# A change to a kernel

A Trainium2 kernel in raw Bass. Each change is traced through the code before it is run; then its result is given, and at the end why.

## The inputs

From the reference program:

~~~python
kernel_name = 'mk_adaln_d4_jaxref_r8_5e1dcc'
~~~

The reference program's inputs, by name, type and shape:

~~~text
L0_attn_hidden_states: float32 [4, 512, 256]
L0_attn_conv_w: float32 [8192, 1, 4]
L0_attn_w_qkv: float32 [256, 8192]
L0_attn_w_z: float32 [256, 4096]
L0_attn_w_b: float32 [256, 32]
L0_attn_w_a: float32 [256, 32]
L0_attn_w_out: float32 [4096, 256]
L0_attn_dt_bias: float32 [32]
L0_attn_A_log: float32 [32]
L0_attn_norm_w: float32 [128]
L0_ffn_gate_w: float32 [16, 256]
L0_ffn_w1: bfloat16 [16, 176, 256]
L0_ffn_w2: bfloat16 [16, 256, 176]
L0_ffn_w3: bfloat16 [16, 176, 256]
L0_ffn_sw1: bfloat16 [352, 256]
L0_ffn_sw2: bfloat16 [256, 352]
L0_ffn_sw3: bfloat16 [352, 256]
L0_c: float32 [4, 256]
L0_wmod: float32 [256, 1536]
L1_attn_wq: float32 [256, 3072]
L1_attn_wkv_a: float32 [256, 128]
L1_attn_kv_norm_w: float32 [64]
L1_attn_wkv_b: float32 [64, 4096]
L1_attn_wo: float32 [2048, 256]
L1_ffn_wq_gate: int32 [704, 256]
L1_ffn_s_gate: float32 [704]
L1_ffn_wq_up: int32 [704, 256]
L1_ffn_s_up: float32 [704]
L1_ffn_wq_down: int32 [256, 704]
L1_ffn_s_down: float32 [256]
L1_c: float32 [4, 256]
L1_wmod: float32 [256, 1536]
L2_attn_Wq_w: float32 [256, 256]
L2_attn_Wq_b: float32 [256]
L2_attn_Wo_w: float32 [256, 256]
L2_attn_Wo_b: float32 [256]
L2_attn_rms_w: float32 [256]
L2_ffn_select_weight: float32 [8, 256, 8]
L2_ffn_select_mean_diff: float32 [8, 256]
L2_ffn_imp_center: float32 [8]
L2_ffn_imp_slope: float32 [8]
L2_ffn_lora_update: float32 [8, 256, 8]
L2_ffn_lora_degen: float32 [8, 256, 8]
L2_ffn_bias_w: float32 [8, 256]
L2_ffn_debias_w: float32 [8, 256]
L2_c: float32 [4, 256]
L2_wmod: float32 [256, 1536]
L3_attn_Wq: float32 [256, 256]
L3_attn_Wk: float32 [256, 256]
L3_attn_Wv: float32 [256, 256]
L3_attn_Wo: float32 [256, 256]
L3_ffn_W1: float32 [1024, 256]
L3_ffn_W2: float32 [256, 1024]
L3_ffn_W3: float32 [1024, 256]
L3_c: float32 [4, 256]
L3_wmod: float32 [256, 1536]
~~~

## The kernel

This version passes the check below. Parts that the changes do not touch are left out, as marked.

~~~python
from contextlib import ExitStack
import numpy as np
import concourse.bass as bass
from concourse import mybir
ALU = mybir.AluOpType
ACT = mybir.ActivationFunctionType
AX_X = mybir.AxisListType.X
F32 = mybir.dt.float32
BF16 = mybir.dt.bfloat16
I32 = mybir.dt.int32
P = 128
NB, S, D = 4, 512, 256
LAYERS = 4
NC = S // P
KD = D // P
HALF = P // 2
NEG = -1.0e30
KH, RPH, DH = 16, 2, 128
# ... lines 19 to 30 left out
def after(eng, sem, count):
    if count > 0:
        eng.wait_ge(sem, count)
# ... lines 34 to 37 left out
class Phase:
    def __init__(self, nc, name):
        self.nc, self.name, self.ctx = nc, name, ExitStack()
        self.sems = []
    def __enter__(self):
        return self
    def sb(self, name, shape, dt=F32):
        return self.ctx.enter_context(self.nc.sbuf_tensor(f"{self.name}_{name}", shape, dt))
    def sem(self, name):
        s = self.ctx.enter_context(self.nc.semaphore(f"{self.name}_{name}"))
        self.sems.append(s)
        return s
    def clear(self):
        ids = sorted(s.num for s in self.sems)
        start = ids[0]
        for a, b in zip(ids, ids[1:] + [None]):
            if b != a + 1:
                self.nc.gpsimd.sem_clear(range(start, a + 1))
                start = b
        self.nc.all_engine_barrier()
    def __exit__(self, *e):
        return self.ctx.__exit__(*e)
class Core:
    def __init__(self, nc, ctx, dram):
        self.nc, self.dram = nc, dram
        sb = lambda n, s, dt=F32: ctx.enter_context(nc.sbuf_tensor(n, s, dt))
# ... lines 64 to 70 stand in the diff
        self.gt = sb("mask_gt", [P, P])
        self.neglt = sb("mask_neglt", [P, P])
        self.causal = sb("mask_causal", [P, P])
        self.blockneg = sb("mask_block", [P, P])
        self.hmask = sb("head_mask", [P, P // DK2])
        self.ident_h = sb("ident_half", [P, P], BF16)
        self.causal_h = sb("mask_causal_half", [P, P], BF16)
        self.blockneg_h = sb("mask_block_half", [P, P], BF16)
        self.ones = sb("ones", [P, P])
# ... lines 80 to 203 stand in the diff
    NT = NB * NC
    with Phase(nc, f"ln{layer}{half}") as ph:
        st = ph.sb("stats", [P, NT, 6])
        mv = ph.sb("mv", [P, NT, 2])
        ve = ph.sb("var_eps", [P, NT])
        rstd = ph.sb("rstd", [P, NT])
        xn = ph.sb("xn", [P, 4, D])
        stats, aggr, vare, rs = ph.sem("stats"), ph.sem("aggr"), ph.sem("vare"), ph.sem("rs")
        normed, turned, kept, gate_in = ph.sem("normed"), ph.sem("turned"), ph.sem("kept"), ph.sem("gate_in")
        with nc.Block() as block:
            fetch = (layer, 1) if half == 0 else (layer + 1, 0)
# ... lines 215 to 221 stand in the diff
                    sp.wait_ge(gate_in, 16)
            @block.vector
            def _(dve):
                for t in range(NT):
                    dve.bn_stats(st[:, t, :], k.x[:, t // NC, t % NC, :]).then_inc(stats, 1)
                for t in range(NT):
                    dve.wait_ge(stats, t + 1)
                    dve.bn_aggr(mv[:, t, :], st[:, t, :]).then_inc(aggr, 1)
                dve.wait_ge(aggr, NT)
# ... lines 231 to 237 left out
            def _(pool):
                pool.wait_ge(vare, 1)
                pool.tensor_tensor(rstd[:, :], ve[:, :], k.nhalf[:, 0:NT], ALU.pow).then_inc(rs, 1)
                if fill:
                    fill(pool)
            @block.tensor
            def _(pe):
                for t in range(NT):
                    b, c = t // NC, t % NC
                    if c == 0:
                        after(pe, kept, KD * (b - 1))
                    pe.wait_ge(normed, t + 1)
                    for f in range(KD):
                        last = pe.transpose(k.bank[2 * f + b % 2][:, c * P:(c + 1) * P], xn[:, t % 4, f * P:(f + 1) * P],
                                            k.ident[:, :])
                    last.then_inc(turned, 1)
            @block.scalar
            def _(act):
                for b in range(NB):
                    act.wait_ge(turned, NC * (b + 1))
                    for f in range(KD):
                        act.activation(k.hT[:, f, b, :], k.bank[2 * f + b % 2][:, :], ACT.Identity,
                                       bias=k.mod[:, layer, 2 * half, f, b:b + 1],
                                       scale=k.mod[:, layer, 2 * half + 1, f, b:b + 1]).then_inc(kept, 1)
        ph.clear()
def add_gated(dve, k, half, b, banks, tmp, tmp_s, out_s, n0):
    for i in range(2):
        g = k.gate[:, half, b, :] if isinstance(b, int) else k.gate[:, half, bass.ds(b, 1), :].rearrange("p o d -> p (o d)")
# ... lines 266 to 272 left out
def finish(k):
    nc = k.nc
    with Phase(nc, "finish") as ph:
        stored = ph.sem("stored")
        with nc.Block() as block:
            @block.sync
            def _(sp):
                sp.dma_start(k.dram["out"].rearrange("b (t p) d -> p b t d", p=P), k.x[:, :, :, :]).then_inc(stored, 16)
                sp.wait_ge(stored, 16)
def delta_gates(k, gates, rates):
    nc, d = k.nc, k.dram
    H = KH * RPH
    with Phase(nc, "gates") as ph:
        w = ph.sb("w", [P, KD, 2 * H])
        rows = ph.sb("rows", [P, 2, H])
# ... lines 288 to 295 left out
        loaded, proj, taken, rate_s = ph.sem("loaded"), ph.sem("proj"), ph.sem("taken"), ph.sem("rate")
        step, expd, sums, exps = ph.sem("step"), ph.sem("expd"), ph.sem("sums"), ph.sem("exps")
        sig, ex_s, turned, row_s, stored = (ph.sem(n) for n in ("sig", "ex", "turned", "row", "stored"))
        flat = lambda t: t[:, :, :, :].rearrange("p h c b -> p (h c b)")
        with nc.Block() as block:
            @block.sync
            def _(sp):
                sp.dma_start(w[:, :, :], d["L0_wba"].rearrange("(k p) n -> p k n", p=P)).then_inc(loaded, 16)
                sp.dma_start(rows[:, 0, :], d["L0_attn_dt_bias"].partition_broadcast(P)).then_inc(loaded, 16)
                sp.dma_start(rows[:, 1, :], d["L0_attn_A_log"].partition_broadcast(P)).then_inc(loaded, 16)
                sp.wait_ge(row_s, 2)
                out = rates.rearrange("k j c (b t) -> (k j c b) t", b=NB)
                sp.dma_start(out[0:4 * P].rearrange("(m p) t -> p m t", p=P), exT[:, :, :]).then_inc(stored, 16)
                sp.dma_start(out[4 * P:], exT[0:RPH * NC * NB, 0, :]).then_inc(stored, 16)
                sp.wait_ge(stored, 32)
            @block.tensor
            def _(pe):
# ... lines 313 to 321 left out
                g = gates[:, :, 0, :, :].rearrange("p h c b -> p h (c b)")
                for i, m in enumerate((k.le, k.gt, k.ones)):
# ... lines 324 to 326 left out
                for m in range(4):
                    last = pe.transpose(k.bank[7][:, m * P:(m + 1) * P], flat(ex)[:, m * P:(m + 1) * P], k.ident[:, :])
                last.then_inc(turned, 1)
            @block.scalar
            def _(act):
                act.wait_ge(loaded, 48)
                act.activation(rate[:, :], rows[:, 1, :], ACT.Exp).then_inc(rate_s, 1)
                act.wait_ge(step, 1)
                act.activation(flat(t1), flat(t0), ACT.Exp).then_inc(expd, 1)
                act.wait_ge(step, 17)
                act.activation(ex[:, :, :, :].rearrange("p h c b -> p h (c b)"),
                               gates[:, :, 0, :, :].rearrange("p h c b -> p h (c b)"), ACT.Exp).then_inc(ex_s, 1)
# ... lines 339 to 343 left out
                act.activation(gates[:, :, 1, :, :], gates[:, :, 1, :, :], ACT.Sigmoid).then_inc(sig, 1)
            @block.vector
            def _(dve):
                for b in range(NB):
                    dve.wait_ge(proj, b + 1)
                    bank = k.bank[b][:, 0:NC * 2 * H].rearrange("p (c h) -> p h c", h=2 * H)
                    dve.tensor_copy(gates[:, :, 1, :, b], bank[:, 0:H, :]).then_inc(taken, 1)
# ... lines 351 to 384 left out
def delta_heads(k):
    with Phase(k.nc, "delta") as ph:
        gates = ph.sb("gates", [P, (KH + 1) * RPH, 5, NC, NB])
# ... lines 388 to 402 left out
def delta_pipeline(k, ph, gates, rates):
    nc, d = k.nc, k.dram
    sb, sem = ph.sb, ph.sem
# ... lines 406 to 443 left out
    bank = k.bank
# ... lines 445 to 466 left out
    def raw(q, n):
# ... lines 468 to 488 left out
    def project(pe, q, n):
        N = count(q, n)
# ... lines 491 to 503 left out
        for kk in range(KD):
# ... lines 505 to 726 left out
    def tap(act, q, n):
        N = count(q, n)
# ... lines 729 to 735 left out
        act.activation(raw(q, n), pj_bank(n), ACT.Copy, scale=taps(n)[:, TAPS - 1:TAPS]).then_inc(s["a_pj"], 1)
    def silu(act, q, n):
        N = count(q, n)
        act.wait_ge(s["v_cv"], N + 1)
        act.activation(raw(q, n), raw(q, n), ACT.Silu).then_inc(s["a_si"], 1)
# ... lines 741 to 754 left out
    def v_scaled(act, t, j):
# ... lines 756 to 761 left out
        for b in range(NB):
            last = act.activation(vs[j][:, b, :], bank[R_BANK[j]][:, b * P:(b + 1) * P], ACT.Copy,
                                  scale=vsc[:, par, c, b:b + 1])
        last.then_inc(h["a_vs"], 1)
    def turned_start(act, t, j):
        act.wait_ge(hs[j]["t_flip"], t + 1)
        act.activation(turn[j][:, CT, :, :], pow_bank(j), ACT.Copy).then_inc(hs[j]["a_ct"], 1)
    def keep_power(act, t, i, j):
        act.wait_ge(s["t_c"], 5 * t + i + 1)
        act.activation(power(i + 1, j)[:, :, :], pow_bank(j), ACT.Copy).then_inc(hs[j]["a_c"], 1)
    def keep_turned(act, t, i, j):
        act.wait_ge(s["t_q"], 5 * t + i + 1)
        act.activation(turn[j][:, CT, :, :], turn_bank(j)[:, :, 1 - T_AT[i], :], ACT.Copy).then_inc(hs[j]["a_ct"], 1)
    def first_block(act, t, j):
        act.wait_ge(s["t_t11"], t + 1)
        act.activation(c_even[j][LO, :, :], turn_bank(j)[LO, :, 0, :], ACT.Copy).then_inc(hs[j]["a_t11"], 1)
# ... lines 778 to 780 left out
        for half in halves:
            last = act.activation(ttb[j][half, :, half], pow_bank(j)[half, :, :], ACT.Copy)
        last.then_inc(hs[j]["a_inv"], 1)
    def left_copy(act, t, j):
        act.wait_ge(s["t_xs"], t + 1)
        act.activation(off[j][HI, :, :], turn_bank(j)[HI, :, 0, :], ACT.Copy).then_inc(hs[j]["a_xs"], 1)
    def corner_copy(act, t, j):
        act.wait_ge(s["t_u12"], t + 1)
        act.activation(ttb[j][LO, :, HI], pow_bank(j)[LO, :, :], ACT.Copy).then_inc(hs[j]["a_u12"], 1)
    def qk_copy(act, t):
        act.wait_ge(s["t_qk"], order(t) + 1)
        for j in HEADS: after(act, hs[j]["p_pt"], t + 1)
        act.activation(qkm[:, :, :], b4(R_BANK[1]), ACT.Copy).then_inc(s["a_qk"], 1)
    def z_copy(act, t, j):
# ... lines 795 to 798 left out
        act.activation(zz[j][:, :, :], b4(R_BANK[j]), ACT.Copy).then_inc(h["a_zs"], 1)
# ... lines 800 to 806 left out
    def y_copy(act, t, j):
# ... lines 808 to 811 left out
        act.activation(ww[j][:, :, :], b4(R_BANK[j]), ACT.Copy).then_inc(hs[j]["a_yt"], 1)
# ... lines 813 to 893 left out
    def convolve(dve, q, n):
        N = count(q, n)
# ... lines 896 to 902 left out
    def norms(dve, q, n):
        N = turned(q, n)
# ... lines 905 to 931 left out
    def kk_mask(dve, t):
        dve.wait_ge(s["t_kk"], order(t) + 1)
        for j in HEADS: after(dve, hs[j]["p_nt"], t + 1)
        dve.tensor_tensor(kkm[:, :, :], b4(R_BANK[0]), mask_bc(k.neglt[:, :], NB), ALU.mult).then_inc(s["v_kk"], 1)
# ... lines 936 to 949 left out
        for half in halves:
# ... lines 951 to 957 left out
        old, new, add = turn[j][:, TS[i], :, :], turn[j][:, TS[i + 1], :, :], turn_bank(j)[:, :, T_AT[i], :]
# ... lines 959 to 1171 left out
        def _(pe):
            pe.wait_ge(s["kq_in"], 32)
            for n in range(V_ITEMS, ITEMS):
                project(pe, -1, n)
            for n in range(2 * NC):
                turn_kq(pe, -1, n)
            kk_prod(pe, -1)
            qk_prod(pe, -1)
        @block.scalar
        def _(act):
            act.wait_ge(s["kq_in"], 32)
            for n in range(V_ITEMS, ITEMS):
                tap(act, -1, n)
                silu(act, -1, n)
            act.wait_ge(s["init_s"], len(zeroed))
            for n in range(2 * NC):
                squares(act, -1, n)
            qk_copy(act, -1)
# ... lines 1190 to 1202 left out
        def _(pool):
            for v in zeroed:
                pool.memset(v[tuple([slice(None)] * len(v.shape))], 0.0).then_inc(s["init_s"], 1)
            pool.memset(kq[:, 1, :, :, S - P:], 0.0)
            pool.memset(gates[:, KH * RPH:, :, :, :], 0.0)
            pool.wait_ge(s["init_s"], len(zeroed))
            next_gates(pool, -1, 0)
            for j in HEADS: injected(pool, -1, j)
            value_scale(pool, -1)
            query_scale(pool, -1)
# ... lines 1213 to 1246 left out
            def _(pe):
                for t in range(STAGES):
                    tensor_stage(pe, t)
            @block.scalar
            def _(act):
                for t in range(STAGES):
                    scalar_stage(act, t)
            @block.vector
            def _(dve):
                for t in range(STAGES):
                    vector_stage(dve, t)
            @block.gpsimd
            def _(pool):
                for t in range(STAGES):
                    pool_stage(pool, t, kh)
# ... lines 1262 to 1264 left out
        def _(pe):
            for j in HEADS: v_turn(pe, 0, j)
            for f in (ks, z_prod, qs, pu):
                for j in HEADS: f(pe, 0, j)
            for j in HEADS: y_turn(pe, 0, j, more=False)
            for j in HEADS: w_out(pe, 0, j)
        @block.scalar
        def _(act):
            for f in (v_scaled, z_copy, mean_sq, y_copy):
                for j in HEADS: f(act, 0, j)
        @block.vector
        def _(dve):
            for f in (rhs, q_state, output):
                for j in HEADS: f(dve, 0, j)
            collect(dve, 0)
        @block.gpsimd
        def _(pool):
            rms(pool, 0)
            for j in HEADS: normed(pool, 0, j)
# ... lines 1284 to 1289 left out
        sl = ph.sb("silu", [P, 2, S])
# ... lines 1291 to 1294 left out
        bank = k.bank
# ... lines 1296 to 1319 left out
            def _(act):
                for n in range(every):
                    m = n % tiles
                    act.wait_ge(up_s, n + 1)
                    after(act, hid_s, n - 1)
                    sc = silu_scale[:, m:m + 1] if silu_scale is not None else 1.0
                    act.activation(sl[:, n % 2, :], bank[n % 2][:, :], ACT.Silu, scale=sc).then_inc(silu_s, 1)
# ... lines 1327 to 1350 left out
        sl = ph.sb("silu", [P, 2, S])
# ... lines 1352 to 1359 left out
        bank = k.bank
# ... lines 1361 to 1433 left out
def experts(k):
# ... lines 1435 to 1437 left out
    with Phase(nc, "moe") as ph:
        w13 = ph.sb("w13", [P, KD, 2, NH0 * P], BF16)
        w2 = ph.sb("w2", [P, NH0, D], BF16)
        spread = ph.sb("spread", [P, NH0 * P], BF16)
        hs = ph.sb("h_split", [P, 3, KD, NB, S], BF16)
        shT = ph.sb("sharesT", [P, NB, S], BF16)
        with Phase(nc, "route") as p2:
# ... lines 1445 to 1454 left out
            loaded, gw_in, cst = (p2.sem(n) for n in ("loaded", "gw_in", "cst"))
# ... lines 1456 to 1460 left out
            part = lambda j, i: hs[:, j, :, 2 * i:2 * i + 2, :].rearrange("p k b n -> p k (b n)")
# ... lines 1462 to 1470 left out
                def _(sp):
                    sp.wait_ge(loaded, 48)
# ... lines 1473 to 1502 left out
                def _(pool):
                    pool.memset(key[:, :, :], -1.0).then_inc(zero, 1)
                    pool.memset(shs[:, :, :], 0.0).then_inc(zero, 1)
                    pool.wait_ge(zero, 2)
                    pool.memset(shs[:, :, 96:97], 1.0).then_inc(zero, 1)
# ... lines 1508 to 1557 left out
        for kk in range(KD):
# ... lines 1559 to 1571 left out
        loaded, made = ph.sem("loaded"), ph.sem("made")
# ... lines 1573 to 1580 left out
            def _(dve):
                dve.wait_ge(loaded, 64)
                dve.tensor_scalar(w[:, :, :, :].rearrange("p k g n -> p (k g n)"), wi[:, :, :, :].rearrange("p k g n -> p (k g n)"),
                                  -128.0, None, ALU.add).then_inc(made, 1)
                dve.tensor_scalar(dw[:, :, :], di[:, :, :], -128.0, None, ALU.add).then_inc(made, 1)
                dve.wait_ge(made, 2)
                dve.tensor_tensor(dw[:, :, :], dw[:, :, :], mask_bc(sd[:, :], NH1), ALU.mult).then_inc(made, 1)
        ph.clear()
        gated_mlp(k, "qmlp_run", NH1, float_up(k, w), dw, silu_scale=su[:, 0, :], up_scale=su[:, 1, :])
def hadamard_mlp(k):
    nc, d = k.nc, k.dram
    with Phase(nc, "hmlp") as ph:
        w = ph.sb("w", [P, KD, 2, HID3])
        dw = ph.sb("dw", [P, NH3, D])
        with Phase(nc, "fwht") as p2:
# ... lines 1596 to 1603 left out
            with nc.Block() as block:
                @block.sync
                def _(sp):
                    sp.wait_ge(up_in, 16)
                @block.vector
                def _(dve):
                    dve.wait_ge(w2_in, 16)
                    for i in range(steps):
                        h = 1 << i
                        src, dst = (va, vb) if i % 2 == 0 else (vb, va)
                        s4 = src[:, :, :].rearrange("p k (n a h) -> p (k n) a h", a=2, h=h)
                        d4 = dst[:, :, :].rearrange("p k (n a h) -> p (k n) a h", a=2, h=h)
                        after(dve, stage, 2 * i)
                        dve.tensor_tensor(d4[:, :, 0, :], s4[:, :, 0, :], s4[:, :, 1, :], ALU.add).then_inc(stage, 1)
                        dve.tensor_tensor(d4[:, :, 1, :], s4[:, :, 0, :], s4[:, :, 1, :], ALU.subtract).then_inc(stage, 1)
                @block.tensor
                def _(pe):
                    pe.wait_ge(stage, 2 * steps)
                    src = va if steps % 2 == 0 else vb
                    for m in range(NH3):
                        for kk in range(KD):
                            last = pe.transpose(k.bank[m // 2][:, (m % 2) * D + kk * P:(m % 2) * D + (kk + 1) * P],
                                                src[:, kk, m * P:(m + 1) * P], k.ident[:, :])
                        if m % 2:
                            last.then_inc(turned, 1)
                @block.scalar
                def _(act):
                    for i in range(NH3 // 2):
                        act.wait_ge(turned, i + 1)
                        act.activation(dw[:, 2 * i:2 * i + 2, :].rearrange("p m n -> p (m n)"), k.bank[i][:, :], ACT.Copy,
                                       scale=HID3 ** -0.5).then_inc(kept, 1)
            p2.clear()
        gated_mlp(k, "hmlp_run", NH3, float_up(k, w), dw)
def attend(k, tag, heads, group, qT, kT, values, oT, blocks=None):
    nc = k.nc
    with Phase(nc, tag) as ph:
# ... lines 1640 to 1654 left out
        bank = k.bank
# ... lines 1656 to 1661 left out
        with nc.Block() as block:
# ... lines 1663 to 1704 left out
            def _(dve):
# ... lines 1706 to 1736 left out
                def scale(h, t):
# ... lines 1738 to 1760 left out
                def _(pool):
                    for h, t in tiles:
                        n = NC * h + t
                        pool.wait_ge(share, n + 1)
                        ev = inner(row(h, t))
                        pool.tensor_tensor(ev, ev, row_bc(bc[:, 1, n % 2, 0:keys(t) // BLOCK], BLOCK), ALU.mult)\
                            .then_inc(scaled, 1)
# ... lines 1768 to 1804 left out
            def _(pe):
                for t in range(NC):
                    for g in range(groups):
                        last = pe.matmul(k.bank[t // 2][:, (t % 2) * D:(t % 2 + 1) * D], oT[:, g, t * P:(t + 1) * P],
                                         wo[:, g, :], start=(g == 0), stop=(g == groups - 1))
                    if t % 2:
                        last.then_inc(done, 1)
# ... lines 1812 to 1824 left out
def latent_attention(k):
    nc, d = k.nc, k.dram
    HG = 2
    with Phase(nc, "mla") as ph:
# ... lines 1829 to 1840 left out
            loaded, q_s, v_s, kept = (p2.sem(n) for n in ("loaded", "q", "v", "kept"))
# ... lines 1842 to 1880 left out
        raw = ph.sb("raw", [P, NC, P])
# ... lines 1882 to 1892 left out
            def _(dve):
                dve.memset(vp[:, :, :, :], 0.0).then_inc(zero, 1)
# ... lines 1895 to 1999 left out
def rotary_prep(k, w, keys, values):
    nc, d = k.nc, k.dram
    G = P // DK2
    with Phase(nc, "rot_prep") as ph:
# ... lines 2004 to 2015 left out
        biased, gated, added, spread = (ph.sem(n) for n in ("biased", "gated", "added", "spread"))
        bank = k.bank
        with nc.Block() as block:
            @block.sync
            def _(sp):
                for b in range(NB):
                    sp.wait_ge(rotated, b + 1)
                    for i in range(HPG):
                        for odd in range(2):
                            dst = keys[32 * i:32 * i + DK2, b * HPG:(b + 1) * HPG, :].rearrange("p (g o) n -> p o g n", o=2)
                            head = HPG * odd + i
                            sp.dma_start(dst[:, odd, :, :], kr[head * DK2:(head + 1) * DK2, b, :, :]).then_inc(spread, 16)
                sp.wait_ge(spread, 16 * 2 * HPG * NB)
# ... lines 2029 to 2063 left out
            def _(act):
                for s in range(NB + 1):
# ... lines 2066 to 2077 left out
                    if s > 0:
# ... lines 2079 to 2090 left out
                        for i in range(2):
                            act.wait_ge(vt, 2 * b + i + 1)
                            act.activation(values[:, b, 2 * i:2 * i + 2, :, 0:DK2].rearrange("p t h n -> p (t h) n"),
                                           bank[2 + i][:, :].rearrange("p (h n) -> p h n", n=DK2), ACT.Copy).then_inc(vts, 1)
            @block.gpsimd
            def _(pool):
                for b in range(NB):
                    pool.wait_ge(sse, b + 1)
                    pool.tensor_tensor(ss[:, 2, b, :], ss[:, 1, b, :], k.nhalf[:, 0:NC], ALU.pow).then_inc(rs, 1)
# ... lines 2100 to 2130 left out
def rotary_attend(k, w, keys, values):
    nc = k.nc
    with Phase(nc, "rot_att") as ph:
# ... lines 2134 to 2136 left out
        raw = ph.sb("weighed", [P, 2, S])
# ... lines 2138 to 2146 left out
        bank = k.bank
# ... lines 2148 to 2173 left out
        with nc.Block() as block:
            @block.tensor
            def _(pe):
                def scores(G, st):
                    for i in range(HPG):
                        after(pe, maxed, nth(G, st, i) - HPG)
                        at = 0
                        rows = keys[32 * i:32 * (i + 1), G, :]
# ... lines 2182 to 2269 left out
            def _(dve):
# ... lines 2271 to 2283 left out
                    dve.scalar_tensor_tensor(own[:, G % 2, :], keys[:, G, :], w["rows"][:, 0:1], ring(("turn", G))[:, :],
                                             ALU.mult, ALU.add).then_inc(shifted, 1)
# ... lines 2286 to 2295 left out
                def add_out(b):
                    for i in range(2):
# ... lines 2298 to 2300 left out
                        dve.tensor_tensor(tmp[:, i, :, :], ring(("out", b, i))[:, :].rearrange("p (t d) -> p t d", t=2),
                                          mask_bc(k.gate[:, 0, b, :], 2), ALU.mult).then_inc(gated, 1)
# ... lines 2303 to 2316 left out
            def _(act):
                def exponent(G, n):
# ... lines 2319 to 2322 left out
                    act.activation(e[:, G % 2 * HPG + i, at:at + width], ring(("exp", G, st, i))[:, 0:width], ACT.Exp,
                                   scale=DK2 ** -0.5).then_inc(expd, 1)
                def take(G):
                    act.wait_ge(weighed, G + 1)
                    after(act, back, G - 1)
                    act.activation(raw[:, G % 2, :], bank[7][:, :], ACT.Copy).then_inc(taken, 1)
                def keep_out(b):
                    after(act, projected, 2 * b)
                    for kk in range(KD):
                        act.wait_ge(turned_out, KD * b + kk + 1)
                        act.activation(oT[:, kk, :], ring(("kept", b, kk))[:, :], ACT.Copy).then_inc(kept, 1)
# ... lines 2334 to 2344 left out
            def _(pool):
                for G in range(NG):
                    for i in range(HPG):
                        pool.wait_ge(expd, nth(G, 1, i))
                        ev = e[:, G % 2 * HPG + i, 0:1024].rearrange("p (a n) -> p a n", a=2)[:, :, 0:P]
                        pool.affine_select(ev, ev, [[0, 2], [1, P]], ALU.is_ge, 0.0, channel_multiplier=-1).then_inc(masked, 1)
                    for i in range(HPG):
                        pool.wait_ge(expd, nth(G, 2, i))
                        ev = e[:, G % 2 * HPG + i, 896:1152].rearrange("p (a n) -> p a n", a=2)
                        pool.affine_select(ev, ev, [[0, 2], [1, P]], ALU.is_ge, 0.0, channel_multiplier=-1).then_inc(masked, 1)
        ph.clear()
def rotary_attention(k):
    nc, d = k.nc, k.dram
    with Phase(nc, "rot") as ph:
# ... lines 2359 to 2362 left out
        loaded, filled = ph.sem("loaded"), ph.sem("filled")
        def loads(sp):
            for n, src in (("wq", "L2_wq"), ("bq", "L2_bq"), ("rms", "L2_rms"), ("wo", "L2_wo"), ("rope", "rope2"),
                           ("rows", "head_rows")):
                sp.dma_start(w[n][tuple([slice(None)] * len(w[n].shape))], d[src]).then_inc(loaded, 16)
            sp.dma_start(w["bo"][:, :], d["L2_attn_Wo_b"].partition_broadcast(P)).then_inc(loaded, 16)
# ... lines 2369 to 2374 left out
            def _(sp):
                sp.wait_ge(loaded, 112)
# ... lines 2377 to 2379 left out
def block_prepare(k, w, keys, queries, values):
    nc = k.nc
    with Phase(nc, "blk_prep") as ph:
        projected, evicted, vproj, vkept = (ph.sem(n) for n in ("projected", "evicted", "vproj", "vkept"))
        bank = k.bank
        with nc.Block() as block:
# ... lines 2386 to 2405 left out
            def _(dve):
                for b in range(NB):
                    for n in range(2 * HPG):
                        dve.wait_ge(projected, 2 * HPG * b + n + 1)
                        if n < HPG:
                            dve.tensor_tensor(keys[:, b * HPG + n, :], bank[n][:, :], w["own"][:, :], ALU.add)\
                                .then_inc(evicted, 1)
                        else:
                            dve.tensor_scalar(queries[:, b * HPG + n - HPG, :], bank[n][:, :], DK2 ** -0.5, None, ALU.mult)\
                                .then_inc(evicted, 1)
            @block.scalar
            def _(act):
                for b in range(NB):
                    for i in range(2):
                        act.wait_ge(vproj, 2 * b + i + 1)
                        act.activation(values[:, b, 2 * i:2 * i + 2, :, :].rearrange("p t h n -> p (t h n)"), bank[i][:, :],
                                       ACT.Copy).then_inc(vkept, 1)
        ph.clear()
def block_attend(k, w, keys, queries, values):
# ... lines 2425 to 2427 left out
    with Phase(nc, "blk_att") as ph:
# ... lines 2429 to 2439 left out
        bank = k.bank
# ... lines 2441 to 2473 left out
        with nc.Block() as block:
# ... lines 2475 to 2566 left out
            def _(dve):
# ... lines 2568 to 2594 left out
                def add_out(b):
                    for i in range(2):
# ... lines 2597 to 2599 left out
                        dve.tensor_tensor(tmp[:, i, :, :], ring(("out", b, i))[:, :].rearrange("p (t d) -> p t d", t=2),
                                          mask_bc(k.gate[:, 0, b, :], 2), ALU.mult).then_inc(gated, 1)
# ... lines 2602 to 2615 left out
            def _(act):
# ... lines 2617 to 2624 left out
                def take(G):
                    act.wait_ge(summed, G + 1)
                    after(act, shared, G - HPG + 1)
                    act.activation(sums[:, G % HPG, :], bank[7][:, :], ACT.Copy).then_inc(taken, 1)
# ... lines 2629 to 2640 left out
            def _(pool):
                def clear_corners(t, done, upto, G, at, n):
                    for i in range(HPG):
                        pool.wait_ge(upto, nth(G, HPG * n + i))
                        ev = t[:, i, at:at + (1024 if n == 1 else 2 * P)].rearrange("p (a n) -> p a n", a=2)[:, :, 0:P]
                        pool.affine_select(ev, ev, [[0, 2], [1, P]], ALU.is_ge, 0.0, channel_multiplier=-1).then_inc(done, 1)
# ... lines 2647 to 2652 left out
def block_attention(k):
    nc, d = k.nc, k.dram
    with Phase(nc, "blk") as ph:
# ... lines 2656 to 2660 left out
        loaded = ph.sem("loaded")
        with Phase(nc, "blk_in") as p2:
            for n, s in (("wkq", [P, KD, 2 * HPG, P]), ("wv", [P, KD, D]), ("own", [P, S])):
                w[n] = p2.sb(n, s)
            def loads(sp):
                for n, src in (("wkq", "L3_wkq"), ("wv", "L3_wv"), ("own", "block_own"), ("seen", "block_seen"),
                               ("wo", "L3_wo"), ("blocks", "block_sums"), ("lift", "block_lift")):
                    sp.dma_start(w[n][tuple([slice(None)] * len(w[n].shape))], d[src]).then_inc(loaded, 16)
                sp.dma_start(w["share"][:, :], d["block_share"].partition_broadcast(P)).then_inc(loaded, 16)
# ... lines 2670 to 2672 left out
                def _(sp):
                    sp.wait_ge(loaded, 128)
# ... lines 2675 to 2677 left out
def low_rank_update(k):
    nc, d = k.nc, k.dram
    N, R = LN_N, LN_N * LN_S
    with Phase(nc, "lora") as ph:
# ... lines 2682 to 2695 left out
        gt = ph.sb("gate", [P, NC, N])
# ... lines 2697 to 2703 left out
        loaded, made = ph.sem("loaded"), ph.sem("made")
        def loads(sp):
            for dst, src in ((wu, "L2_wu"), (md, "L2_md"), (dg, "L2_degen")):
                sp.dma_start(dst[tuple([slice(None)] * len(dst.shape))], d[src]).then_inc(loaded, 16)
            sp.dma_start(mb[:, :, :].rearrange("p n d -> p (n d)"), d["L2_ffn_select_mean_diff"].partition_broadcast(P))\
                .then_inc(loaded, 16)
            sp.dma_start(sl[:, 0, :], d["L2_ffn_imp_slope"].partition_broadcast(P)).then_inc(loaded, 16)
            sp.dma_start(sl[:, 1, :], d["L2_ffn_imp_center"].partition_broadcast(P)).then_inc(loaded, 16)
        layernorm(k, 2, 1, loads)
        with nc.Block() as block:
            @block.vector
            def _(dve):
                dve.memset(neg[:, :], -1.0).then_inc(made, 1)
                dve.memset(key[:, :, :], -1.0).then_inc(made, 1)
                dve.memset(bb[:, :, :], 0.0).then_inc(made, 1)
                dve.wait_ge(loaded, 96)
                for kk in range(KD):
                    dve.tensor_tensor(shared[:, kk, :].rearrange("p (n s) -> p n s", s=LN_S),
                                      wu[:, kk, :].rearrange("p (n s) -> p n s", s=LN_S), row_bc(md[:, kk, :], LN_S), ALU.mult).then_inc(made, 1)
        ph.clear()
        names = "ht tk tok pr df nn ssq sco st sig top keys mark pick bt btc out tmp fin".split()
        with nc.Fori(0, NB) as b:
            with Phase(nc, "lora_run") as p2:
                s = {n: p2.sem(n) for n in names}
                pr_bank = k.bank[2][:, :].rearrange("p (t n) -> p t n", t=NC)
                with nc.Block() as block:
                    @block.tensor
                    def _(pe):
                        pe.wait_ge(s["ht"], 1)
                        for t in range(NC):
                            for kk in range(KD):
                                last = pe.transpose(k.bank[t // 2][:, (t % 2) * D + kk * P:(t % 2) * D + (kk + 1) * P],
                                                    ht[:, kk, t * P:(t + 1) * P], k.ident[:, :])
# ... lines 2737 to 2745 left out
                        for t in range(NC):
                            last = pe.transpose(k.bank[3][:, t * P:(t + 1) * P], bb[:, t, :], k.ident[:, :])
# ... lines 2748 to 2754 left out
                    def _(act):
                        for i in range(2):
                            act.wait_ge(s["tk"], i + 1)
                            act.activation(htok[:, 2 * i:2 * i + 2, :].rearrange("p t d -> p (t d)"), k.bank[i][:, :], ACT.Copy)\
# ... lines 2759 to 2768 left out
                        act.activation(gt[:, :, :], sc[:, :, :], ACT.Sigmoid).then_inc(s["sig"], 1)
                        act.wait_ge(s["bt"], 1)
                        act.activation(bT[:, :, :].rearrange("p t n -> p (t n)"), k.bank[3][:, :], ACT.Copy).then_inc(s["btc"], 1)
                    @block.vector
                    def _(dve):
# ... lines 2774 to 2791 left out
                        for t in range(NC):
                            dve.max(m8[:, t, :], gt[:, t, :]).then_inc(s["top"], 1)
# ... lines 2794 to 2796 left out
                        for t in range(NC):
                            dve.match_replace(mr[:, t, :], key[:, t, :], gt[:, t, :], -2.0).then_inc(s["mark"], 1)
# ... lines 2799 to 2810 left out
                                                     k.bank[4 + i][:, :].rearrange("p (t d) -> p t d", t=2), ALU.mult, ALU.add)\
                                .then_inc(s["fin"], 1)
                        dve.wait_ge(s["fin"], 2)
                        dve.tensor_tensor(y[:, :, :], y[:, :, :], row_bc(m8[:, :, 0], D), ALU.mult).then_inc(s["fin"], 1)
                        dve.wait_ge(s["fin"], 3)
                        dve.tensor_tensor(y[:, :, :], y[:, :, :], htok[:, :, :], ALU.add).then_inc(s["fin"], 1)
                        dve.wait_ge(s["fin"], 4)
                        add_gated(dve, k, 1, b, [y[:, 2 * i:2 * i + 2, :].rearrange("p t d -> p (t d)") for i in range(2)],
                                  tmp, s["tmp"], s["fin"], 0)
# ... lines 2820 to 2827 stand in the diff
        ("a1", lambda k: latent_attention(k)),
        ("f1", lambda k: quantised_mlp(k)),
        ("a2", lambda k: rotary_attention(k)),
        ("f2", lambda k: low_rank_update(k)),
        ("a3", lambda k: block_attention(k)),
        ("f3", lambda k: hadamard_mlp(k)),
    ]
def program(nc, dram, upto=None):
    with ExitStack() as ctx:
        k = Core(nc, ctx, dram)
# ... lines 2838 to 2842 left out
def constants(bf16):
    i, j = np.arange(P)[:, None], np.arange(P)[None, :]
    c = {
        "masks": np.stack([i == j, i <= j, i > j, -1.0 * (i < j), NEG * (j > i),
# ... lines 2847 to 2858 left out
    c["head_mask"] = (i // DK2 == np.arange(P // DK2)[None, :]).astype(np.float32)
# ... lines 2860 to 2865 left out
    scale = f32((DN + DR) ** -0.5)
    c["rope1_q"] = scale * np.stack([np.tile(np.concatenate([-sin, sin], 1).T, (2, 1)), np.tile(cos.T, (4, 1))], 1)
# ... lines 2868 to 2874 left out
    spread = np.zeros((P, NH0 * P), np.float32)
    for part in range(3):
        spread[32 * part:32 * part + EXPERTS] = e == np.arange(EXPERTS)[:, None]
    spread[96:97] = e == EXPERTS
    c["spread"] = spread.astype(bf16)
    return c
def layout(x):
# ... lines 2882 to 2888 left out
    for l in range(4):
        o[f"L{l}_cT"] = t(x[f"L{l}_c"].T)
        o[f"L{l}_wmod"] = x[f"L{l}_wmod"]
# ... lines 2892 to 2956 left out
def kernel(**inputs):
# ... lines 2958 to 2962 left out
    dram = {n[3:]: nc.dram_tensor(n, a.shape, mybir.dt.from_np(a.dtype), kind="ExternalInput").ap()
            for n, a in arrays.items()}
    dram["out"] = nc.dram_tensor("out", (NB, S, D), F32, kind="ExternalOutput").ap()
# ... lines 2966 to 2968 left out
~~~

## The check

Each version is built for the chip and then run in the instruction-level simulator with its race detector on. The run must end, and the outputs must be finite and agree with the reference within bounds. A version can fail by a data race, a semaphore race, a deadlock, NaN or inf, wrong values, a read of memory that it has not written, or a refusal by the build. The simulator fills memory that was never written with NaN and refuses most reads of bytes that still belong to an earlier tile.

## Change 1, to the kernel above

~~~diff
--- before.py
+++ after.py
@@ -64,7 +64,7 @@
         self.x = sb("x_res", [P, NB, NC, D])
         self.gate = sb("gate", [P, 2, NB, D])
         self.mod = sb("mod", [P, LAYERS, 4, KD, NB])
-        self.later = nc.dram_tensor("later_gates", (LAYERS - 1, 2, P, NB, D), F32).ap()
+        self.later = nc.dram_tensor("later_gates", (LAYERS, 2, NB, D), F32).ap()
         self.hT = sb("hT", [P, KD, NB, S])
         self.ident = sb("ident", [P, P])
         self.le = sb("mask_le", [P, P])
@@ -80,124 +80,88 @@
         self.nhalf = sb("nhalf", [P, 2 * NB * NC])
         self.phalf = sb("phalf", [P, NB * NC])
         self.bank = [ctx.enter_context(nc.psum_tensor(f"bank{i}", [P, 512], F32)) for i in range(8)]
-def setup(k):
-    nc, d = k.nc, k.dram
-    with Phase(nc, "setup") as ph:
-        loaded = ph.sem("loaded")
-        consts = ph.sem("consts")
-        with nc.Block() as block:
-            @block.sync
-            def _(sp):
-                sp.dma_start(k.x[:, :, :, :], d["x"].rearrange("b (t p) d -> p b t d", p=P)).then_inc(loaded, 16)
-                for i, m in enumerate((k.ident, k.le, k.gt, k.neglt, k.causal, k.blockneg)):
-                    sp.dma_start(m[:, :], d["masks"][i]).then_inc(loaded, 16)
-                sp.dma_start(k.hmask[:, :], d["head_mask"]).then_inc(loaded, 16)
-                sp.wait_ge(loaded, 16 * 8)
-            @block.vector
-            def _(dve):
-                dve.memset(k.ones[:, :], 1.0).then_inc(consts, 1)
-                dve.memset(k.nhalf[:, :], -0.5).then_inc(consts, 1)
-                dve.memset(k.phalf[:, :], 0.5).then_inc(consts, 1)
-                dve.wait_ge(loaded, 16 * 8)
-                for half, full in ((k.ident_h, k.ident), (k.causal_h, k.causal), (k.blockneg_h, k.blockneg)):
-                    dve.tensor_copy(half[:, :], full[:, :]).then_inc(consts, 1)
-        ph.clear()
-def modulations(k, later):
+def opening(k):
     nc, d = k.nc, k.dram
     with Phase(nc, "mod") as ph:
         cT = ph.sb("cT", [P, LAYERS, KD, NB])
-        w = ph.sb("w", [P, 2, KD, 6 * D])
-        cbc = ph.sb("cbc", [P, LAYERS, KD, NB, P])
-        raw = ph.sb("raw", [P, 4, 2 * D])
-        side = ph.sb("side", [P, 4, 2 * D])
-        gate = ph.sb("gate", [P, 2, 2, NB, D])
-        c_in, silu, spread = ph.sem("c_in"), ph.sem("silu"), ph.sem("spread")
-        w_in, stored = [[ph.sem(f"{n}{i}") for i in range(2)] for n in ("w_in", "stored")]
-        mods, mods_kept = ph.sem("mods"), ph.sem("mods_kept")
-        gates, raw_s, side_s = ph.sem("gates"), ph.sem("raw"), ph.sem("side")
-        size_s, gates_kept = ph.sem("size"), ph.sem("gates_kept")
+        w = ph.sb("w", [P, LAYERS, KD, 6 * D])
+        raw = ph.sb("raw", [P, 2 * D])
+        side = ph.sb("side", [P, 2 * D])
+        gate = ph.sb("gate", [P, 2, D])
+        loaded, consts = ph.sem("loaded"), ph.sem("consts")
+        c_in, silu, w_in = ph.sem("c_in"), ph.sem("silu"), [ph.sem(f"w_in{l}") for l in range(LAYERS)]
+        mods, mods_kept, gates = ph.sem("mods"), ph.sem("mods_kept"), ph.sem("gates")
+        raw_s, side_s, size_s, gates_kept = ph.sem("raw"), ph.sem("side"), ph.sem("size"), ph.sem("gates_kept")
+        stored, gate_in = ph.sem("stored"), ph.sem("gate_in")
         parts = (0, 1, 3, 4)
-        mod_bank = lambda l: k.bank[5 + l % 2]
-        gate_of = lambda l: k.gate if l == 0 else gate[:, l % 2]
+        rows = lambda l: slice(32 * l, 32 * l + NB)
+        flat = lambda t, l: t[rows(l), :, :].rearrange("b g d -> b (g d)")
         with nc.Block() as block:
             @block.sync
             def _(sp):
                 for l in range(LAYERS):
                     sp.dma_start(cT[:, l, :, :], d[f"L{l}_cT"].rearrange("(k p) b -> p k b", p=P)).then_inc(c_in, 16)
                 for l in range(LAYERS):
-                    if l > 1:
-                        sp.wait_ge(gates, 4 * (l - 1))
-                    sp.dma_start(w[:, l % 2, :, :], d[f"L{l}_wmod"].rearrange("(k p) n -> p k n", p=P)).then_inc(w_in[l % 2], 16)
-                for l in range(1, LAYERS):
-                    sp.wait_ge(gates_kept, 4 * (l + 1))
-                    sp.dma_start(later[l - 1].rearrange("g p b d -> p g b d"), gate_of(l)).then_inc(stored[l % 2], 16)
-                sp.wait_ge(stored[0], 16)
-                sp.wait_ge(stored[1], 32)
+                    sp.dma_start(w[:, l, :, :], d[f"L{l}_wmod"].rearrange("(k p) n -> p k n", p=P)).then_inc(w_in[l], 16)
+                    if l == 0:
+                        sp.dma_start(k.x[:, :, :, :], d["x"].rearrange("b (t p) d -> p b t d", p=P)).then_inc(loaded, 16)
+                for i, m in enumerate((k.ident, k.le, k.gt, k.neglt, k.causal, k.blockneg)):
+                    sp.dma_start(m[:, :], d["masks"][i]).then_inc(loaded, 16)
+                sp.dma_start(k.hmask[:, :], d["head_mask"]).then_inc(loaded, 16)
+                for l in range(LAYERS):
+                    sp.wait_ge(gates_kept, l + 1)
+                    sp.dma_start(k.later[l].rearrange("g b d -> b g d"), gate[rows(l), :, :]).then_inc(stored, 16)
+                sp.wait_ge(stored, 16 * LAYERS)
+                sp.dma_start(k.gate[:, :, :, :].rearrange("p g b d -> p (g b d)"),
+                             k.later[0].rearrange("g b d -> (g b d)").partition_broadcast(P)).then_inc(gate_in, 16)
+                sp.wait_ge(loaded, 16 * 8)
+                sp.wait_ge(gate_in, 16)
             @block.scalar
             def _(act):
                 act.wait_ge(c_in, 16 * LAYERS)
                 act.activation(cT[:, :, :, :], cT[:, :, :, :], ACT.Silu).then_inc(silu, 1)
-                act.wait_ge(silu, 1)
-                def broadcast(l):
-                    for kk in range(KD):
-                        for b in range(NB):
-                            last = act.activation(cbc[:, l, kk, b, :], k.ones[:, :], ACT.Copy,
-                                                  scale=cT[:, l, kk, b:b + 1])
-                    last.then_inc(spread, 1)
-                broadcast(0)
                 for l in range(LAYERS):
-                    if l + 1 < LAYERS:
-                        broadcast(l + 1)
-                    for n in range(4):
-                        act.wait_ge(gates, 4 * l + n + 1)
-                        after(act, gates_kept, 4 * (l - 1) + n + 1)
-                        act.activation(raw[:, n, :], k.bank[1 + n][:, :], ACT.Copy, scale=4.0).then_inc(raw_s, 1)
+                    act.wait_ge(gates, l + 1)
+                    act.activation(raw[rows(l), :], k.bank[1][rows(l), :], ACT.Copy, scale=4.0).then_inc(raw_s, 1)
             @block.tensor
             def _(pe):
+                pe.wait_ge(silu, 1)
                 for l in range(LAYERS):
-                    pe.wait_ge(w_in[l % 2], 16 * (l // 2 + 1))
-                    pe.wait_ge(silu, 1)
-                    after(pe, mods_kept, 4 * (l - 1))
+                    pe.wait_ge(w_in[l], 16)
+                    both = lambda kk: w[:, l, kk, :].rearrange("p (g r d) -> p g r d", g=2, r=3)[:, :, 2, :]
+                    for kk in range(KD):
+                        last = pe.matmul(k.bank[1][rows(l), :].rearrange("b (g d) -> b g d", g=2), cT[:, l, kk, :],
+                                         both(kk), start=(kk == 0), stop=(kk == KD - 1))
+                    last.then_inc(gates, 1)
                     for i, part in enumerate(parts):
                         for f in range(KD):
                             for kk in range(KD):
-                                last = pe.matmul(mod_bank(l)[:, (i * KD + f) * NB:(i * KD + f + 1) * NB],
-                                                 w[:, l % 2, kk, part * D + f * P:part * D + (f + 1) * P], cT[:, l, kk, :],
+                                last = pe.matmul(k.bank[4 + l][:, (i * KD + f) * NB:(i * KD + f + 1) * NB],
+                                                 w[:, l, kk, part * D + f * P:part * D + (f + 1) * P], cT[:, l, kk, :],
                                                  start=(kk == 0), stop=(kk == KD - 1))
                     last.then_inc(mods, 1)
-                    pe.wait_ge(spread, l + 1)
-                    for g, part in enumerate((2, 5)):
-                        for b in range(NB):
-                            n = 2 * g + b // 2
-                            if b % 2 == 0:
-                                after(pe, raw_s, 4 * (l - 1) + n + 1)
-                            for kk in range(KD):
-                                last = pe.matmul(k.bank[1 + n][:, (b % 2) * D:(b % 2 + 1) * D],
-                                                 cbc[:, l, kk, b, :], w[:, l % 2, kk, part * D:(part + 1) * D],
-                                                 start=(kk == 0), stop=(kk == KD - 1))
-                            if b % 2:
-                                last.then_inc(gates, 1)
             @block.vector
             def _(dve):
+                dve.memset(k.ones[:, :], 1.0).then_inc(consts, 1)
+                dve.memset(k.nhalf[:, :], -0.5).then_inc(consts, 1)
+                dve.memset(k.phalf[:, :], 0.5).then_inc(consts, 1)
                 for l in range(LAYERS):
+                    dve.wait_ge(raw_s, l + 1)
+                    dve.tensor_scalar(side[rows(l), :], raw[rows(l), :], 0.0, -0.5, ALU.is_ge, ALU.add).then_inc(side_s, 1)
+                    dve.wait_ge(side_s, l + 1)
+                    dve.tensor_tensor(raw[rows(l), :], raw[rows(l), :], side[rows(l), :], ALU.mult).then_inc(size_s, 1)
+                    dve.wait_ge(size_s, l + 1)
+                    dve.scalar_tensor_tensor(flat(gate, l), raw[rows(l), :], 0.5, side[rows(l), :], ALU.max, ALU.mult)\
+                        .then_inc(gates_kept, 1)
                     dve.wait_ge(mods, l + 1)
                     n = KD * NB
                     for i in range(4):
                         dve.tensor_scalar(k.mod[:, l, i, :, :].rearrange("p k b -> p (k b)"),
-                                          mod_bank(l)[:, i * n:(i + 1) * n], float(i % 2), None, ALU.add)\
+                                          k.bank[4 + l][:, i * n:(i + 1) * n], float(i % 2), None, ALU.add)\
                             .then_inc(mods_kept, 1)
-                    if l > 2:
-                        dve.wait_ge(stored[l % 2], 16)
-                    for n in range(4):
-                        dve.wait_ge(raw_s, 4 * l + n + 1)
-                        after(dve, gates_kept, 4 * (l - 1) + n + 1)
-                        dve.tensor_scalar(side[:, n, :], raw[:, n, :], 0.0, -0.5, ALU.is_ge, ALU.add).then_inc(side_s, 1)
-                        dve.wait_ge(side_s, 4 * l + n + 1)
-                        dve.tensor_tensor(raw[:, n, :], raw[:, n, :], side[:, n, :], ALU.mult).then_inc(size_s, 1)
-                        dve.wait_ge(size_s, 4 * l + n + 1)
-                        out = gate_of(l)[:, n // 2, 2 * (n % 2):2 * (n % 2) + 2, :].rearrange("p b d -> p (b d)")
-                        dve.scalar_tensor_tensor(out, raw[:, n, :], 0.5, side[:, n, :], ALU.max, ALU.mult)\
-                            .then_inc(gates_kept, 1)
+                dve.wait_ge(loaded, 16 * 8)
+                for half, full in ((k.ident_h, k.ident), (k.causal_h, k.causal), (k.blockneg_h, k.blockneg)):
+                    dve.tensor_copy(half[:, :], full[:, :]).then_inc(consts, 1)
         ph.clear()
 def layernorm(k, layer, half, loads=None, fill=None):
     nc = k.nc
@@ -215,7 +179,8 @@
             @block.sync
             def _(sp):
                 if 0 < fetch[0] < LAYERS:
-                    sp.dma_start(k.gate[:, fetch[1], :, :], k.later[fetch[0] - 1, fetch[1]]).then_inc(gate_in, 16)
+                    sp.dma_start(k.gate[:, fetch[1], :, :].rearrange("p b d -> p (b d)"),
+                                 k.later[fetch[0], fetch[1]].rearrange("b d -> (b d)").partition_broadcast(P)).then_inc(gate_in, 16)
                 if loads:
                     loads(sp)
                 if 0 < fetch[0] < LAYERS:
@@ -2820,8 +2785,7 @@
                 p2.clear()
 def stages():
     return [
-        ("setup", lambda k: setup(k)),
-        ("mods", lambda k: modulations(k, k.later)),
+        ("opening", lambda k: opening(k)),
         ("ln00", lambda k: layernorm(k, 0, 0)),
         ("a0", lambda k: delta_heads(k)),
         ("f0", lambda k: experts(k)),
~~~

### Trace

1. The hunks in order.
 - `later_gates` changes from `(LAYERS - 1, 2, P, NB, D)` to `(LAYERS, 2, NB, D)` in DRAM.
 - `setup` and `modulations` become one phase, `opening`. `w` holds four layers, `raw`, `side` and `gate` hold layer l on partitions 32l..32l+3, and `cbc` and `spread` are gone.
 - SP: per-layer `w_in`, `loaded` moved in, four stores to `k.later`, then a broadcast load of `k.gate`.
 - ACT: Silu, then one eviction of bank 1 per layer.
 - PE: gate products into bank 1 by quadrant, modulation products into banks 4 to 7.
 - DVE: constants, the gate formula, `k.mod`, half-precision copies.
 - `layernorm` fetches from the new `k.later` with a partition broadcast.
 - `stages` lists `opening` once.

2. DRAM layout. The store is `k.later[l].rearrange("g b d -> b g d")` from `gate[rows(l), :, :]`. Both sides are [4, 2, 256]; partition 32l+b is batch b, so `later[l, g, b, d]` receives gate g of batch b. The last slice is l=3, within 4. The source partitions come from dim 0, as required, here with a step of one row. In `layernorm`, `k.later[fetch[0], fetch[1]]` is [4, 256], flattened to 1024 and broadcast over 128 partitions into `k.gate[:, fetch[1]]`, also 1024 wide. The old index `fetch[0] - 1` matched slices for layers 1..3; the new `fetch[0]` matches slices 0..3. For `fetch` = (1, 0), (2, 1) and (3, 1) the slices are 1, 2 and 3, all written. The guard `0 < fetch[0] < LAYERS` excludes layer 0 and layer 4. The indices agree.

3. Who fills layer 0's gates? Formerly DVE wrote `k.gate` directly. Now SP waits `stored` for 16 * 4 = 64, then loads `k.gate` "p (g b d)", 2048 wide, from `later[0]` flattened in the same g, b, d order. The four stores share `stored`, but the only wait is for the full sum 64, so no partial fill can satisfy it. The Trainium skill's DMA page says that only the full increment means the data has landed, and that a dependent DMA must be issued after waiting on it; this line does so. `gate_in` 16 is awaited before SP ends.

4. SP counts. `c_in`: 4 × 16 = 64, which ACT awaits. `w_in[l]`: one DMA each, 16. `loaded`: x, six masks and hmask make 8, so 128, awaited by both DVE and SP. `stored` and `gate_in` are covered in step 3. Every DMA is awaited before the phase clears its semaphores.

5. Deadlock? SP issues all loads before its first wait, `gates_kept >= 1`. PE waits on `silu` (ACT, after `c_in`) and on `w_in[l]`. ACT waits `gates >= l+1`, and PE emits it before the modulation products of the same layer. DVE waits `raw_s >= l+1`, then `mods >= l+1`. PE waits on neither DVE nor the evictions, so no cycle can form. At l=0 the values are gates 1, raw_s 1, side_s 1, size_s 1, gates_kept 1, mods 1. At l=3 all are 4, and SP's fourth wait of 4 is met. Each of these counters has one incrementing engine.

6. Removed waits. `after(pe, mods_kept, ...)` protected banks 5 and 6 when layers alternated; now layer l owns bank 4+l (4, 5, 6, 7), so nothing is reused. `after(pe, raw_s, ...)` protected banks 1..4; now layer l writes bank 1 only at partitions 32l..32l+3, once. The wait on `gates` before overwriting `w` is unnecessary with four slots. `after(act, gates_kept, ...)` protected `raw`; each layer now has its own partitions. `stored[l % 2]` protected `gate`; it too has separate partitions now. ACT's `wait_ge(silu, 1)` served the broadcast, which is gone; PE keeps its own.

7. Gate matmul legality. The stationary operand `cT[:, l, kk, :]` is [128, 4]; the moving operand is `w[:, l, kk, :]` as "p (g r d)" at r=2, [128, 2, 256] with offsets 512 and 1280, namely parts 2 and 5 as in the old `enumerate((2, 5))`. The output is [4, 2, 256], 512 fp32, one bank. Its start partitions are 0, 32, 64 and 96, which the TensorE page of the Trainium skill allows as column-tile positions. Contraction uses all 128 rows, so there is only one row tile.

8. Can `start` flags destroy sums? At kk=0 the group clears bank 1 in quadrant l; kk=1 follows at once and accumulates. No other group opens in that bank and quadrant. In banks 4..7 the eight groups of four columns each run sequentially, kk 0 then 1, so a later group's clear touches only finished sums. Their data remain, since only bits are cleared.

9. Is bank 1 a conflict? ACT may read quadrant 0 for layer 0 while PE writes quadrant 1 for layer 1; no wait orders these. The bytes are disjoint. The PSUM page of the Trainium skill measured different quadrants of one bank as clean, with collisions counted per bank × quadrant. ACT's read of quadrant l is ordered after PE's write by `gates >= l+1`, incremented by the kk=1 matmul. By the quadrant rule this closes; a checker working by whole bank would object, which is the remaining uncertainty.

10. DVE formula. `side` = (raw >= 0) − 0.5; `raw` *= `side`; out = max(raw, 0.5) * side: the same three operations and constants as before. Each read of a fresh result has a wait: `raw_s`, `side_s`, `size_s`. All SBUF inputs of one instruction start at partition 32l, so the two-quadrant hang does not apply. `flat(gate, l)` is [4, 512], equal to `raw[rows(l)]`, with g outermost as in the matmul output. Rows outside 32l..32l+3 are never written, but every read is sliced by `rows(l)`, so no unwritten memory is met.

11. `k.mod`: bank 4+l columns i*8..i*8+7, ordered f then b, go to `[:, l, i, k, b]`. The widths are 8 and 8, and the last range is 24..31. PE wrote columns (i*KD+f)*4, up to 31. PE's concurrent work lies in bank 1 or the next bank.

12. Constants: DVE writes `ones`, `nhalf` and `phalf` without readers in the phase; the bf16 copies follow `loaded >= 128`. `consts` and `mods_kept` are only incremented here. `clear` runs after the Block has closed; how the Block's end drains the engines is not printed, so nothing more is claimed for that.

13. Space: `w` grows by 24,576 bytes per partition, while `cbc` loses 16,384, `raw` and `side` lose 6,144 each, and `gate` loses 14,336. The phase shrinks.

14. Weighing: indices, counts, operand shapes and dependences all hold. The riskiest new access is the shared bank 1 in step 9, answered by `rows = lambda l: slice(32 * l, 32 * l + NB)`, which puts each layer in its own quadrant. The next is the reload of `k.gate`, answered by `sp.wait_ge(stored, 16 * LAYERS)`. A pass is forecast, with a bank-level conflict the leading alternative.

Verdict before the run: it passes the check (chance of passing: 84 in 100).

### Result

The version passed the check. It also gave the right result on a Trainium2 chip.

## Why change 1 passed

A near version failed with a semaphore race:

~~~text
SemaphoreRace: PE (I-96) waits for semaphore $104 mod_w_in >= 16, which can be met by SP (I-56) (incremented it to 16) and also by SP (I-60) (incremented it to 64): on hardware the wait may pass after either.
~~~

From that version to this one:

~~~diff
--- before.py
+++ after.py
@@ -90,5 +90,5 @@
         gate = ph.sb("gate", [P, 2, D])
         loaded, consts = ph.sem("loaded"), ph.sem("consts")
-        c_in, silu, w_in = ph.sem("c_in"), ph.sem("silu"), ph.sem("w_in")
+        c_in, silu, w_in = ph.sem("c_in"), ph.sem("silu"), [ph.sem(f"w_in{l}") for l in range(LAYERS)]
         mods, mods_kept, gates = ph.sem("mods"), ph.sem("mods_kept"), ph.sem("gates")
         raw_s, side_s, size_s, gates_kept = ph.sem("raw"), ph.sem("side"), ph.sem("size"), ph.sem("gates_kept")
@@ -103,5 +103,5 @@
                     sp.dma_start(cT[:, l, :, :], d[f"L{l}_cT"].rearrange("(k p) b -> p k b", p=P)).then_inc(c_in, 16)
                 for l in range(LAYERS):
-                    sp.dma_start(w[:, l, :, :], d[f"L{l}_wmod"].rearrange("(k p) n -> p k n", p=P)).then_inc(w_in, 16)
+                    sp.dma_start(w[:, l, :, :], d[f"L{l}_wmod"].rearrange("(k p) n -> p k n", p=P)).then_inc(w_in[l], 16)
                     if l == 0:
                         sp.dma_start(k.x[:, :, :, :], d["x"].rearrange("b (t p) d -> p b t d", p=P)).then_inc(loaded, 16)
@@ -128,5 +128,5 @@
                 pe.wait_ge(silu, 1)
                 for l in range(LAYERS):
-                    pe.wait_ge(w_in, 16 * (l + 1))
+                    pe.wait_ge(w_in[l], 16)
                     both = lambda kk: w[:, l, kk, :].rearrange("p (g r d) -> p g r d", g=2, r=3)[:, :, 2, :]
                     for kk in range(KD):
~~~

The place most easily broken is the load of the four weight layers. SP issues four `w` DMAs without a wait between them, and PE must not start layer l before that layer's DMA has landed. This version gives each layer its own semaphore: `.then_inc(w_in[l], 16)` met by `pe.wait_ge(w_in[l], 16)`, one DMA and one full sum.

The near version put all four DMAs on one `w_in` and waited for `16 * (l + 1)`. Its message names PE's wait for `mod_w_in >= 16`, which SP (I-56), bringing it to 16, or SP (I-60), bringing it to 64, can meet. The deciding rule is on the DMA page of the Trainium skill: DMAs in flight that share a semaphore can fill one another's count, and it advises one semaphore per in-flight slot. The message applies the same rule.

Where `loaded`, `c_in` and `stored` are shared, the waits ask for the whole sum: 128, 64 and 64. The `k.gate` reload follows `sp.wait_ge(stored, 16 * LAYERS)`. Bank 1 is shared by layers, but `rows` puts each in its own 32-partition quadrant, which the PSUM page measured as clean. The chip run also gave the right result.

The trace in hindsight. Steps 3 and 4, which decide the pass, hold. Step 4, "`w_in[l]`: one DMA each, 16", holds the deciding fact in a clause; the full-sum rule was argued only for `stored` in step 3. Recounted: `loaded` 8 × 16 = 128; `w` grows 24,576 bytes, `cbc` was 16,384, `raw` and `side` shrink 6,144 each, `gate` 14,336. Two clauses are inexact, though neither changes the verdict. In step 5 not all loads come before SP's first wait, since the `k.gate` reload follows `sp.wait_ge(stored, 16 * LAYERS)`. In step 11 PE, which never waits for DVE, may be in any later layer's bank and not only the next, and those banks are still distinct from the one DVE reads. The run settles step 9's doubt: the checker accepted reads and writes in different quadrants of bank 1. Step 12 left the Block's drain open as not printed.

To carry over. When a change lets several DMAs be in flight at once, check each semaphore they share: a wait for less than the full sum is safe only if each increment that it does not count is ordered after the wait or after the increments that it counts, and otherwise the DMAs need separate semaphores, while a wait for the full sum may share one.
